# A change to a kernel

A Trainium2 kernel in raw Bass for eight cores. Each change is traced through the code before it is run; then its result is given, and at the end why.

## The inputs

From the reference program:

~~~python
kernel_name = 'mk_seq_postln_d1_jaxref_1024_1dc81e'
def setup_inputs(seed: int = 0):
    np.random.seed(seed)
    _w = jnp.asarray
    def _L0_attn_setup():
        import jax, jax.numpy as jnp
        import numpy as np
        N_HEADS = 16
        CHUNK = 128
        def _phi(x):
            return jax.nn.elu(x) + 1.0
        key = jax.random.key(seed)
        ks = jax.random.split(key, 5)
        d = 1024
        scale = (2.0 / (d + d)) ** 0.5
        W = lambda k: jax.random.normal(k, (d, d), jnp.float32) * scale
        return {'x': jax.random.normal(ks[0], (4, 4096, d), jnp.float32), 'Wq': W(ks[1]), 'bq': jnp.zeros((d,), jnp.float32), 'Wk': W(ks[2]), 'bk': jnp.zeros((d,), jnp.float32), 'Wv': W(ks[3]), 'bv': jnp.zeros((d,), jnp.float32), 'Wo': W(ks[4]), 'bo': jnp.zeros((d,), jnp.float32)}
    _L0_attn_in = _L0_attn_setup()
    def _L0_ffn_setup():
        import jax, jax.numpy as jnp
        import numpy as np
        TOP_K = 2
        key = jax.random.key(seed)
        k1, k2, k3 = jax.random.split(key, 3)
        B, S, H, E = (4, 2048, 1024, 8)
        x = jax.random.normal(k1, (B, S, H), dtype=jnp.float32)
        gate_w = jax.random.normal(k2, (E, H), dtype=jnp.float32) / np.sqrt(H)
        gate_b = jnp.zeros((E,), dtype=jnp.float32)
        expert_w = jax.random.normal(k3, (E, H, H), dtype=jnp.float32) / np.sqrt(H)
        expert_b = jnp.zeros((E, H), dtype=jnp.float32)
        return {'x': x, 'gate_w': gate_w, 'gate_b': gate_b, 'expert_w': expert_w, 'expert_b': expert_b}
    _L0_ffn_in = _L0_ffn_setup()
    _d = {
        "L0_attn_x": _L0_attn_in["x"],
        "L0_attn_Wq": _L0_attn_in["Wq"],
        "L0_attn_bq": _L0_attn_in["bq"],
        "L0_attn_Wk": _L0_attn_in["Wk"],
        "L0_attn_bk": _L0_attn_in["bk"],
        "L0_attn_Wv": _L0_attn_in["Wv"],
        "L0_attn_bv": _L0_attn_in["bv"],
        "L0_attn_Wo": _L0_attn_in["Wo"],
        "L0_attn_bo": _L0_attn_in["bo"],
        "L0_ffn_gate_w": _L0_ffn_in["gate_w"],
        "L0_ffn_gate_b": _L0_ffn_in["gate_b"],
        "L0_ffn_expert_w": _L0_ffn_in["expert_w"],
        "L0_ffn_expert_b": _L0_ffn_in["expert_b"],
    }
    _x0 = _d["L0_attn_x"]
    _d["L0_attn_x"] = jax.random.normal(jax.random.fold_in(jax.random.key(seed), 1), (8, 4096, 1024), dtype=_x0.dtype)
    del _x0
    return _d
~~~

## The kernel

This version passes the check below.

~~~python
import numpy as np
from contextlib import ExitStack
import concourse.bass as bass
import concourse.mybir as mybir
from concourse.bass_utils import run_bass_kernel_spmd
F32 = mybir.dt.float32
BF16 = mybir.dt.bfloat16
I32 = mybir.dt.int32
U32 = mybir.dt.uint32
AF = mybir.ActivationFunctionType
ALU = mybir.AluOpType
AX = mybir.AxisListType
S = 4096
DM = 1024
NE = 8
KB = 8
NCH = 32
NSC = 8
CAP = 4096
NROW = NE * CAP + 128
NT = 39
NDYN = 31
FW = 1048
F_TOK, F_POS, F_GATE = 1040, 1041, 1043
BW = 1056
OOB = 1 << 20
EPS = 1e-5
W_AT = 16512
ORDER = [0, 1, 2, 4, 5, 6, 3, 7]
C_TRI, C_IOTA, C_B16, C_B32, C_P, C_T1 = 0, 128, 144, 160, 176, 177
C_BQ, C_BK, C_BV, C_GB, C_GW, C_TOK = 178, 186, 194, 202, 210, 274
C_N = 306
class Streams:
    def __init__(self, nc, es):
        self.nc = nc
        self.es = es
        self.q = {k: [] for k in ("PE", "DVE", "ACT", "POOL", "SP")}
        self.sem = {}
        self.seen = {k: {} for k in self.q}
    def _sem(self, name):
        if name not in self.sem:
            self.sem[name] = [self.es.enter_context(self.nc.semaphore(name)), 0]
        return self.sem[name]
    def wait(self, eng, *toks):
        for tok in toks:
            if tok is None or tok[1] <= 0:
                continue
            name, val = tok
            if self.seen[eng].get(name, 0) >= val:
                continue
            self.seen[eng][name] = val
            h = self._sem(name)[0]
            self.q[eng].append(lambda e, h=h, v=val: e.wait_ge(h, v))
    def op(self, eng, fn, inc=None, k=1):
        if inc is None:
            self.q[eng].append(fn)
            return None
        s = self._sem(inc)
        s[1] += k
        h = s[0]
        self.q[eng].append(lambda e, fn=fn, h=h, k=k: fn(e).then_inc(h, k))
        return (inc, s[1])
    def last(self, name):
        return (name, self._sem(name)[1])
def build():
    nc = bass.Bass("TRN2", target_bir_lowering=False)
    ext = lambda n, sh, d=F32: nc.dram_tensor(n, sh, d, kind="ExternalInput").ap()
    dx = ext("x", [S, DM])
    dxt = ext("xt", [NSC, 128, KB, 512])
    dw = [ext(n, [128, KB, DM]) for n in ("wq", "wk", "wv", "wo")]
    dew = ext("ew", [NE, 128, KB, DM])
    deb = ext("eb", [NE, DM])
    dbo = ext("bo", [128, DM])
    dcb = ext("cb", [128, C_N])
    dcc = ext("cc", [128, 256])
    dout = nc.dram_tensor("out", [S, DM], F32, kind="ExternalOutput").ap()
    drm = lambda n, sh, d: nc.dram_tensor(n, sh, d, kind="Internal").ap()
    escr = drm("escr", [NE, 128, KB * DM], BF16)
    xs = drm("xs", [NROW, BW], BF16)
    xfd = drm("xfd", [NROW, FW], F32)
    y2d = drm("y2d", [S, DM], F32)
    es = ExitStack()
    sb = lambda n, sh, d: es.enter_context(nc.sbuf_tensor(n, sh, d))
    W = [sb(f"W{k}", [128, 8 * DM], BF16) for k in range(KB)]
    wcol = lambda m, k, c0, n: W[k][:, m * DM + c0: m * DM + c0 + n]
    xt = [[wcol(4, k, j * 512, 512) for k in range(KB)] for j in range(2)]
    qt = [[wcol(5, f, j * 512, 512) for f in range(KB)] for j in range(2)]
    kt = [[wcol(6, f, j * 512, 512) for f in range(KB)] for j in range(2)]
    msc = [[wcol(7, 2 * j + hf, 0, 1024) for hf in range(2)] for j in range(2)]
    attn = [wcol(7, 4 + j, 0, 1024) for j in range(2)]
    attnT = [wcol(7, 6 + j, 0, 1024) for j in range(2)]
    AR = sb("AR", [128, 18144], F32)
    ar_at = [0]
    def area(n, d=F32):
        per = 1 if d == F32 else 2
        lo = ar_at[0] * per
        ar_at[0] += n // per
        return (AR[:] if d == F32 else AR[:].bitcast(d))[:, lo:lo + n]
    vext_t = area(8320, BF16)
    vext = lambda j, c: vext_t[:, j * 4160 + c * 1040: j * 4160 + (c + 1) * 1040]
    tmp = area(2048)
    x0c = [area(1024) for j in range(2)]
    ktm = [area(1024, BF16) for j in range(2)]
    x1b = [area(BW, BF16) for j in range(3)]
    x1T = [area(1024, BF16) for j in range(2)]
    cbc = area(1024)
    S_b = [area(1040, BF16) for j in range(2)]
    xf = [area(FW) for j in range(4)][::-1]
    padt = xf[3]
    ar_end = ar_at[0]
    ar_at[0] = 0
    NXT, NXF, NY = 6, 8, 4
    xTb = [area(1024, BF16) for j in range(NXT)]
    XF = [area(FW) for j in range(NXF)]
    Y = [area(1024) for j in range(NY)]
    xb = [area(1040, BF16) for j in range(2)]
    assert ar_end == 18144 and ar_at[0] <= ar_end - FW
    S_f = sb("S_f", [128, 520], F32)
    cb = sb("cbs", [128, C_N], F32)
    id_b = sb("id_b", [128, 128], BF16)
    stri_b = sb("stri_b", [128, 128], BF16)
    ones_b = sb("ones_b", [128, 128], BF16)
    gw_b = sb("gw_b", [128, 64], BF16)
    eb16 = sb("eb16", [16, 1024], BF16)
    tok_i = sb("tok_i", [128, 32], I32)
    acc16 = [sb(f"acc16{j}", [128, 16], BF16) for j in range(2)]
    lnst = [sb(f"lnst{j}", [128, 12], F32) for j in range(3)]
    mnv = [sb(f"mnv{j}", [128, 2], F32) for j in range(3)]
    rstd = [sb(f"rstd{j}", [128, 1], F32) for j in range(3)]
    nmr = [sb(f"nmr{j}", [128, 1], F32) for j in range(3)]
    epst = sb("epst", [128, 1], F32)
    nht = sb("nht", [128, 1], F32)
    rden = [sb(f"rden{j}", [128, 16], F32) for j in range(2)]
    lg = [sb(f"lg{j}", [128, 8], F32) for j in range(2)]
    ngm = [sb(f"ngm{j}", [128, 1], F32) for j in range(2)]
    eg = [sb(f"eg{j}", [128, 8], F32) for j in range(2)]
    sg = [sb(f"sg{j}", [128, 1], F32) for j in range(2)]
    rg = [sb(f"rg{j}", [128, 1], F32) for j in range(2)]
    t8 = [sb(f"t8{j}", [128, 8], F32) for j in range(2)]
    ix8 = [sb(f"ix8{j}", [128, 8], U32) for j in range(2)]
    ixf = [sb(f"ixf{j}", [128, 2], F32) for j in range(2)]
    oh = [sb(f"oh{j}", [128, 16], BF16) for j in range(2)]
    pr = [sb(f"pr{j}", [128, 16], F32) for j in range(2)]
    wT = [sb(f"wT{j}", [16, 128], BF16) for j in range(2)]
    st16 = lambda i: S_f[:, i * 16:(i + 1) * 16]
    st16i = lambda i: S_f[:].bitcast(I32)[:, i * 16:(i + 1) * 16]
    nf, cum, le, len_, pp, pidx = [st16(i) for i in range(6)]
    ni, nx, up, pad_i = [st16i(i) for i in range(6, 10)]
    ecol, scol = S_f[:, 160:162], S_f[:, 162:164]
    tab = S_f[:].bitcast(I32)[:, 164:168]
    PS = es.enter_context(nc.psum_tensor("PS", [128, 4096], F32))
    PSB = PS[:].bitcast(BF16)
    bank = lambda b, n=512: PS[:, b * 512: b * 512 + n]
    bankb = lambda b: PSB[:, b * 1024:(b + 1) * 1024]
    Q = Streams(nc, es)
    bfree = {b: [] for b in range(8)}
    ring = [0]
    def take():
        b = 4 + ring[0] % 4
        ring[0] += 1
        Q.wait("PE", *bfree[b])
        return b
    def dma(eng, sem, out, in_):
        return Q.op(eng, lambda e: e.dma_start(out, in_), inc=sem, k=16)
    limits = {}
    def limit(e, n):
        if n not in limits:
            r = e.alloc_register(f"limit{n}")
            e.reg_mov(r, n)
            limits[n] = r
        return limits[n]
    def scatter(sem, out, idx, in_, last):
        return Q.op("POOL", lambda e: e.indirect_dma_start(
            out=out, out_offset=bass.IndirectOffsetOnAxis(ap=idx, axis=0),
            in_=in_, in_offset=None, bounds_check=limit(e, last), oob_is_err=False),
            inc=sem, k=16)
    def gather(sem, out, in_, idx, last):
        return Q.op("POOL", lambda e: e.indirect_dma_start(
            out=out, out_offset=None, in_=in_,
            in_offset=bass.IndirectOffsetOnAxis(ap=idx, axis=0),
            bounds_check=limit(e, last), oob_is_err=False), inc=sem, k=16)
    v_cb = dma("SP", "dcb", cb[:], dcb)
    v_bo = dma("SP", "dbo", cbc, dbo)
    dma("POOL", "dcc", id_b[:], dcc[:, 0:128])
    v_cc = dma("POOL", "dcc", stri_b[:], dcc[:, 128:256])
    first = [None] * KB
    for k in range(KB):
        dma("POOL", f"dq{k}", xt[0][k], dxt[0, :, k, :])
        first[k] = dma("POOL", f"dq{k}", wcol(0, k, 0, DM), dw[0][:, k, :])
    xt_tok = {0: None}
    def load_xt(s, free):
        Q.wait("POOL", *free)
        j = s % 2
        for k in range(KB):
            xt_tok[s] = dma("POOL", f"dxt{j}", xt[j][k], dxt[s, :, k, :])
    load_xt(1, [])
    for k in range(KB):
        wk_tok = dma("POOL", "dk", wcol(1, k, 0, DM), dw[1][:, k, :])
    for k in range(KB):
        wv_tok = dma("POOL", "dv", wcol(2, k, 0, DM), dw[2][:, k, :])
    for k in range(KB):
        wo_tok = dma("POOL", "dwo", wcol(3, k, 0, DM), dw[3][:, k, :])
    dma("POOL", "deb", eb16[0:8, :], deb)
    v_eb = dma("POOL", "deb", eb16[8:16, :], deb)
    Q.op("DVE", lambda e: e.memset(vext_t, 1.0), inc="cdv")
    Q.op("DVE", lambda e: e.memset(S_f[:], 0.0), inc="cdv")
    Q.op("DVE", lambda e: e.memset(S_b[0], 0.0), inc="cdv")
    Q.op("DVE", lambda e: e.memset(S_b[1], 0.0), inc="cdv")
    Q.op("DVE", lambda e: e.memset(ones_b[:], 1.0), inc="cdv")
    Q.op("DVE", lambda e: e.memset(epst[:], EPS), inc="cdv")
    Q.op("DVE", lambda e: e.memset(nht[:], -0.5), inc="cdv")
    def make_pad(tile):
        v0 = Q.op("DVE", lambda e: e.memset(tile, 0.0), inc="cdv")
        Q.wait("DVE", v0)
        Q.op("DVE", lambda e: e.memset(tile.bitcast(I32)[:, 512:513], OOB), inc="cdv")
        return Q.op("DVE", lambda e: e.memset(
            tile.bitcast(I32)[:, F_TOK:F_TOK + 1], OOB), inc="cdv")
    v_pad = make_pad(padt)
    for j in range(3):
        v_pad = Q.op("DVE", lambda e, j=j: e.memset(x1b[j][:, 1024:BW], 0.0), inc="cdv")
        v_pad = Q.op("DVE", lambda e, j=j: e.memset(xf[j][:, 1024:FW], 0.0), inc="cdv")
    Q.wait("DVE", v_cb)
    Q.op("DVE", lambda e: e.tensor_copy(gw_b[:], cb[:, C_GW:C_GW + 64]), inc="cdv")
    Q.op("DVE", lambda e: e.tensor_copy(tok_i[:], cb[:, C_TOK:C_TOK + 32]), inc="cdv")
    v_const = Q.op("DVE", lambda e: e.tensor_copy(
        acc16[0][:], cb[:, C_B32:C_B32 + 16]), inc="cdv")
    v_bvb = Q.op("DVE", lambda e: e.tensor_copy(
        x1b[0][:, 0:1024].rearrange("p (k m) -> p k m", m=128),
        cb[:, C_BV:C_BV + 8].unsqueeze(2).broadcast_to([128, 8, 128])), inc="cdv")
    acc_tok = [v_const, None]
    Q.wait("ACT", v_cb)
    Q.wait("PE", v_const, v_cc)
    Q.wait("ACT", v_const)
    Q.wait("POOL", v_const)
    zb0 = padt.bitcast(BF16)[:, 0:BW]
    ini_tok = [None]
    def init_rows(e_i, after):
        r = slice(e_i * CAP, e_i * CAP + 128)
        Q.wait("SP", v_pad, after)
        dma("SP", "dini", xs[r, :], zb0)
        ini_tok[0] = dma("SP", "dini", xfd[r, :], padt)
        xf_free[3] = [ini_tok[0]]
    qt_tok = [[None] * KB, [None] * KB]
    kt_tok = [[None] * KB, [None] * KB]
    qt_free = [[], []]
    kt_free = [[], []]
    v_tok = [[[None, None] for _ in range(4)] for _ in range(2)]
    v_free = [[[] for _ in range(4)] for _ in range(2)]
    et_free = [None, None]
    et_n = [0]
    unit_done = {}
    def unit_mm(s, u, b, k):
        j = s % 2
        if u < 16:
            m, f = u // 8, u % 8
            lt = wcol(m, k, f * 128, 128)
            rh = xt[j][k]
        else:
            c, hh = (u - 16) // 2, u % 2
            lt = xt[j][k][:, c * 128:(c + 1) * 128]
            rh = wcol(2, k, hh * 512, 512)
        return Q.op("PE", lambda e: e.matmul(bank(b), lt, rh, start=(k == 0),
                                             stop=(k == KB - 1)),
                    inc="cpe" if k == KB - 1 else None)
    def unit_out(s, u, b, vpe):
        j = s % 2
        unit_done[(s, u)] = vpe
        if u < 16:
            m, f = u // 8, u % 8
            dst = (qt, kt)[m][j][f]
            bc = cb[:, (C_BQ, C_BK)[m] + f:(C_BQ, C_BK)[m] + f + 1]
            i = et_n[0] % 2
            et_n[0] += 1
            e1 = tmp[:, i * 1024:i * 1024 + 512]
            e2 = tmp[:, i * 1024 + 512:(i + 1) * 1024]
            Q.wait("ACT", vpe, et_free[i])
            Q.op("ACT", lambda e: e.activation(e1, bank(b), AF.Exp, bias=bc), inc="cac")
            va = Q.op("ACT", lambda e: e.activation(e2, bank(b), AF.Relu, bias=bc),
                      inc="cac")
            bfree[b] = [va]
            Q.wait("DVE", va, *(qt_free, kt_free)[m][j])
            vd = Q.op("DVE", lambda e: e.scalar_tensor_tensor(
                dst, e1, 1.0, e2, ALU.min, ALU.add), inc="cdv")
            et_free[i] = vd
            (qt_tok, kt_tok)[m][j][f] = vd
        else:
            c, hh = (u - 16) // 2, u % 2
            dst = vext(j, c)[:, hh * 520:(hh + 1) * 520].rearrange(
                "p (h w) -> p h w", w=65)[:, :, 0:64]
            Q.wait("ACT", vpe, *v_free[j][c])
            va = Q.op("ACT", lambda e: e.activation(
                dst, bank(b).rearrange("p (h w) -> p h w", w=64), AF.Copy), inc="cac")
            bfree[b] = [va]
            v_tok[j][c][hh] = va
    def unit(s, u):
        b = take()
        Q.wait("PE", xt_tok[s])
        vpe = None
        for k in range(KB):
            vpe = unit_mm(s, u, b, k)
        unit_out(s, u, b, vpe)
    done = [None] * 8
    for k in range(KB):
        Q.wait("PE", first[k])
        for i in range(8):
            done[i] = unit_mm(0, i, i, k)
    for i in range(8):
        unit_out(0, i, i, done[i])
    for s, us, tok in ((1, range(0, 8), xt_tok[1]), (0, range(8, 16), wk_tok),
                       (0, range(16, 18), wv_tok)):
        Q.wait("PE", tok)
        for u in us:
            i = u % 8
            Q.wait("PE", *bfree[i])
            for k in range(KB):
                vpe = unit_mm(s, u, i, k)
            unit_out(s, u, i, vpe)
    Id = id_b[:]
    ktm_tok, ktm_free = [None, None], [None, None]
    msc_tok, msc_free = [[None, None], [None, None]], [None, None]
    attn_tok, attn_free = [None, None], [None, None]
    attnT_tok, attnT_free = [None, None], [None, None]
    sb_tok = {}
    sf_tok = [None, None]
    sb_free = [None, None]
    rden_tok = [None, None]
    x0_set, x0_free = {}, [None, None]
    x0_add = {}
    res_tok, bn_tok, ln_tok, x1b_tok = {}, {}, {}, {}
    xf_free = [[], [], [], []]
    x1b_free = [[], [], []]
    x1T_tok, x1T_free = {}, [None, None]
    gate_tok, oh_tok, fac_tok = {}, {}, {}
    small_free = [[], []]
    pos_tok, meta_tok = {}, {}
    oh_free = [[], []]
    def preset_x0(g):
        Q.wait("SP", x0_free[g % 2], c_tok[0])
        x0_set[g] = dma("SP", f"dc{g % 2}", x0c[g % 2], cbc)
    def add_x0(g):
        Q.wait("POOL", x0_set[g])
        x0_add[g] = Q.op("POOL", lambda e: e.dma_start(
            x0c[g % 2], dx[g * 128:(g + 1) * 128, :], accum_op=ALU.add),
            inc=f"dx{g % 2}", k=16)
    def stage_kt(g):
        p, c, j = (g // 4) % 2, g % 4, g % 2
        b = take()
        vpe = None
        for f in range(KB):
            Q.wait("PE", kt_tok[p][f])
            vpe = Q.op("PE", lambda e, f=f: e.transpose(
                bankb(b)[:, f * 128:(f + 1) * 128],
                kt[p][f][:, c * 128:(c + 1) * 128], Id),
                inc="cpe" if f == KB - 1 else None)
        Q.wait("DVE", vpe, ktm_free[j])
        ktm_tok[j] = Q.op("DVE", lambda e: e.tensor_copy(ktm[j], bankb(b)), inc="cdv")
        bfree[b] = [ktm_tok[j]]
    def stage_scores(g):
        p, c, j = (g // 4) % 2, g % 4, g % 2
        done = [None, None]
        for hf in range(2):
            Q.wait("PE", *bfree[2 * hf], *bfree[2 * hf + 1])
            for jj in range(4):
                f = hf * 4 + jj
                Q.wait("PE", qt_tok[p][f], kt_tok[p][f])
                for par in range(2):
                    r = slice(par * 64, par * 64 + 64)
                    cc = slice(c * 128, (c + 1) * 128)
                    o = PS[:, (2 * hf + par) * 512 + jj * 128:
                           (2 * hf + par) * 512 + (jj + 1) * 128]
                    done[hf] = Q.op("PE", lambda e, o=o, r=r, cc=cc, f=f: e.matmul(
                        o, kt[p][f][r, cc], qt[p][f][r, cc], start=True, stop=True),
                        inc="cpe" if (jj, par) == (3, 1) else None)
        for hf in range(2):
            Q.wait("DVE", done[hf], msc_free[j])
            msc_tok[j][hf] = Q.op("DVE", lambda e, hf=hf: e.tensor_tensor(
                msc[j][hf].rearrange("p (h w) -> p h w", w=128),
                PS[:, hf * 1024:(hf + 1) * 1024].rearrange("p (h w) -> p h w", w=128),
                cb[:, C_TRI:C_TRI + 128].unsqueeze(1).broadcast_to([128, 8, 128]),
                ALU.mult), inc="cdv")
            bfree[2 * hf] = bfree[2 * hf + 1] = [msc_tok[j][hf]]
        if c == 3:
            kt_free[p] = [done[1]]
    def stage_numden(g):
        p, c, j = (g // 4) % 2, g % 4, g % 2
        Sb = S_b[(g + 1) % 2]
        vx = vext(p, c)
        if g > 0:
            Q.wait("PE", *sb_tok[g - 1])
        vnd = None
        for hf in range(2):
            Q.wait("PE", msc_tok[j][hf], *v_tok[p][c])
            Q.wait("PE", *bfree[2 * hf], *bfree[2 * hf + 1])
            for jj in range(4):
                f = hf * 4 + jj
                col = (2 * hf + jj // 2) * 512 + (jj % 2) * 130
                qp = qt[p][f][:, c * 128:(c + 1) * 128]
                Q.op("PE", lambda e, col=col, qp=qp, f=f: e.matmul(
                    PS[:, col:col + 130], qp, Sb[:, f * 130:(f + 1) * 130],
                    start=True, stop=False))
                for par in range(2):
                    h = 2 * f + par
                    mc = par * 512 + jj * 128
                    vnd = Q.op("PE", lambda e, col=col, par=par, h=h, mc=mc, hf=hf: e.matmul(
                        PS[:, col + par * 65: col + par * 65 + 65],
                        msc[j][hf][:, mc:mc + 128], vx[:, h * 65:(h + 1) * 65],
                        start=False, stop=(par == 1)),
                        inc="cpe" if (hf, jj, par) == (1, 3, 1) else None)
        msc_free[j] = vnd
        sb_free[(g + 1) % 2] = vnd
        if c == 3:
            qt_free[p] = [vnd]
        num = PS[:, 0:2048].rearrange("p (b w) -> p b w", w=512)[:, :, 0:260].rearrange(
            "p b (h w) -> p b h w", w=65)
        Q.wait("DVE", vnd, rden_tok[j])
        vr = Q.op("DVE", lambda e: e.reciprocal(
            rden[j][:].rearrange("p (b h w) -> p b h w", h=4, w=1),
            num[:, :, :, 64:65]), inc="cdv")
        Q.wait("DVE", vr, attn_free[j])
        vd = Q.op("DVE", lambda e: e.tensor_tensor(
            attn[j].rearrange("p (b h w) -> p b h w", h=4, w=64),
            num[:, :, :, 0:64],
            rden[j][:].rearrange("p (b h w) -> p b h w", h=4, w=1).broadcast_to(
                [128, 4, 4, 64]), ALU.mult), inc="cdv")
        attn_tok[j] = vd
        for b in range(4):
            bfree[b] = [vd]
    def stage_state(g):
        p, c, j = (g // 4) % 2, g % 4, g % 2
        vx = vext(p, c)
        Q.wait("PE", ktm_tok[j], *v_tok[p][c])
        vpe = None
        for hf in range(2):
            b = take()
            for jj in range(4):
                for par in range(2):
                    h = hf * 8 + 2 * jj + par
                    vpe = Q.op("PE", lambda e, b=b, jj=jj, par=par, h=h: e.matmul(
                        PS[par * 64:par * 64 + 64, b * 512 + jj * 65: b * 512 + jj * 65 + 65],
                        ktm[j][:, h * 64:(h + 1) * 64], vx[:, h * 65:(h + 1) * 65],
                        start=True, stop=True),
                        inc="cpe" if (jj, par) == (3, 1) else None)
            sl = slice(hf * 260, hf * 260 + 260)
            Q.wait("DVE", vpe, sf_tok[hf], *(sb_tok[g - 1] if g > 0 else []))
            sf_tok[hf] = Q.op("DVE", lambda e, b=b, sl=sl: e.tensor_tensor(
                S_f[:, sl], bank(b, 260), S_f[:, sl], ALU.add), inc="cdv")
            bfree[b] = [sf_tok[hf]]
        ktm_free[j] = vpe
        v_free[p][c] = [vpe]
        out = []
        for par in range(2):
            r = slice(par * 64, par * 64 + 64)
            Q.wait("ACT", *sf_tok, sb_free[j])
            out.append(Q.op("ACT", lambda e, r=r, par=par: e.activation(
                S_b[j][r, :].rearrange("p (f w) -> p f w", w=130)[:, :, par * 65:par * 65 + 65],
                S_f[r, :].rearrange("p (f w) -> p f w", w=65), AF.Copy), inc="cac"))
        sb_tok[g] = out
    def stage_attnT(g):
        j = g % 2
        b = take()
        Q.wait("PE", attn_tok[j])
        vpe = None
        for f in range(KB):
            vpe = Q.op("PE", lambda e, f=f: e.transpose(
                bankb(b)[:, f * 128:(f + 1) * 128],
                attn[j][:, f * 128:(f + 1) * 128], Id),
                inc="cpe" if f == KB - 1 else None)
        attn_free[j] = vpe
        Q.wait("ACT", vpe, attnT_free[j])
        attnT_tok[j] = Q.op("ACT", lambda e: e.activation(attnT[j], bankb(b), AF.Copy),
                            inc="cac")
        bfree[b] = [attnT_tok[j]]
    def stage_oproj(g):
        j, x, y = g % 2, g % 4, g % 3
        Q.wait("PE", attnT_tok[j], wo_tok)
        vb = None
        for hh in range(2):
            b = take()
            vpe = None
            for k in range(KB):
                vpe = Q.op("PE", lambda e, b=b, k=k, hh=hh: e.matmul(
                    bank(b), attnT[j][:, k * 128:(k + 1) * 128],
                    wcol(3, k, hh * 512, 512),
                    start=(k == 0), stop=(k == KB - 1)),
                    inc="cpe" if k == KB - 1 else None)
            sl = slice(hh * 512, (hh + 1) * 512)
            Q.wait("DVE", vpe, x0_add[g], *xf_free[x])
            vr = Q.op("DVE", lambda e, b=b, sl=sl: e.tensor_tensor(
                xf[x][:, sl], bank(b), x0c[j][:, sl], ALU.add), inc="cdv")
            bfree[b] = [vr]
            Q.wait("DVE", vr)
            vb = Q.op("DVE", lambda e, sl=sl, hh=hh: e.bn_stats(
                lnst[y][:, hh * 6:(hh + 1) * 6], xf[x][:, sl]), inc="cdv")
            x0_free[j] = vr
        attnT_free[j] = vpe
        Q.wait("DVE", vb)
        va = Q.op("DVE", lambda e: e.bn_aggr(mnv[y][:], lnst[y][:]), inc="cdv")
        Q.wait("POOL", va)
        ve = Q.op("POOL", lambda e: e.tensor_tensor(
            rstd[y][:], mnv[y][:, 1:2], epst[:], ALU.add), inc="cpl")
        Q.wait("POOL", ve)
        vp = Q.op("POOL", lambda e: e.tensor_tensor(
            rstd[y][:], rstd[y][:], nht[:], ALU.pow), inc="cpl")
        Q.wait("POOL", vp)
        res_tok[g] = Q.op("POOL", lambda e: e.tensor_scalar(
            nmr[y][:], mnv[y][:, 0:1], rstd[y][:, 0:1], -1.0, ALU.mult, op1=ALU.mult),
            inc="cpl")
    def stage_ln(g):
        x, y, z = g % 4, g % 3, g % 3
        val = xf[x][:, 0:1024]
        Q.wait("ACT", res_tok[g], *x1b_free[z])
        x1b_tok[g] = Q.op("ACT", lambda e: e.activation(
            x1b[z][:, 0:1024], val, AF.Identity, bias=nmr[y][:, 0:1],
            scale=rstd[y][:, 0:1]), inc="cac")
        Q.wait("ACT", x1b_tok[g])
        ln_tok[g] = Q.op("ACT", lambda e: e.activation(
            val, val, AF.Identity, bias=nmr[y][:, 0:1], scale=rstd[y][:, 0:1]),
            inc="cac")
    def stage_x1T(g):
        x, j = g % 3, g % 2
        b = take()
        Q.wait("PE", x1b_tok[g])
        vpe = None
        for f in range(KB):
            vpe = Q.op("PE", lambda e, f=f: e.transpose(
                bankb(b)[:, f * 128:(f + 1) * 128],
                x1b[x][:, f * 128:(f + 1) * 128], Id),
                inc="cpe" if f == KB - 1 else None)
        x1b_free[x] = [vpe]
        Q.wait("ACT", vpe, x1T_free[j])
        x1T_tok[g] = Q.op("ACT", lambda e: e.activation(x1T[j], bankb(b), AF.Copy),
                          inc="cac")
        bfree[b] = [x1T_tok[g]]
    def stage_gate(g):
        j = g % 2
        b = take()
        Q.wait("PE", x1T_tok[g])
        vpe = None
        for k in range(KB):
            vpe = Q.op("PE", lambda e, k=k: e.matmul(
                bank(b, 8), x1T[j][:, k * 128:(k + 1) * 128],
                gw_b[:, k * 8:(k + 1) * 8], start=(k == 0), stop=(k == KB - 1)),
                inc="cpe" if k == KB - 1 else None)
        x1T_free[j] = vpe
        Q.wait("DVE", vpe, *small_free[j])
        vl = Q.op("DVE", lambda e: e.tensor_tensor(
            lg[j][:], bank(b, 8), cb[:, C_GB:C_GB + 8], ALU.add), inc="cdv")
        bfree[b] = [vl]
        Q.wait("DVE", vl)
        vm = Q.op("DVE", lambda e: e.reduce_max(ngm[j][:], lg[j][:], AX.X, negate=True),
                  inc="cdv")
        Q.wait("ACT", vm)
        gate_tok[g] = Q.op("ACT", lambda e: e.activation(
            eg[j][:], lg[j][:], AF.Exp, bias=ngm[j][:, 0:1], accum_out=sg[j][:]),
            inc="cac")
    def stage_top2(g):
        j, x = g % 2, g % 4
        Q.wait("DVE", gate_tok[g])
        vr = Q.op("DVE", lambda e: e.reciprocal(rg[j][:], sg[j][:]), inc="cdv")
        vt = Q.op("DVE", lambda e: e.max(t8[j][:], eg[j][:]), inc="cdv")
        Q.wait("DVE", vr, vt)
        vi = Q.op("DVE", lambda e: e.max_index(ix8[j][:], t8[j][:], eg[j][:]), inc="cdv")
        vg = Q.op("DVE", lambda e: e.tensor_scalar(
            xf[x][:, F_GATE:F_GATE + 2], t8[j][:, 0:2], rg[j][:, 0:1], None, ALU.mult),
            inc="cdv")
        Q.wait("DVE", vi)
        vf = Q.op("DVE", lambda e: e.tensor_copy(ixf[j][:], ix8[j][:, 0:2]), inc="cdv")
        Q.wait("DVE", vf, *oh_free[j])
        vo = Q.op("DVE", lambda e: e.tensor_tensor(
            oh[j][:].rearrange("p (l e) -> p l e", e=8),
            cb[:, C_IOTA:C_IOTA + 16].rearrange("p (l e) -> p l e", e=8),
            ixf[j][:].unsqueeze(2).broadcast_to([128, 2, 8]), ALU.is_equal), inc="cdv")
        oh_tok[g] = vo
        Q.wait("DVE", vo)
        fac_tok[g] = Q.op("DVE", lambda e: e.tensor_tensor(
            xf[x][:, 1024:1040].rearrange("p (l e) -> p l e", e=8),
            oh[j][:].rearrange("p (l e) -> p l e", e=8),
            t8[j][:, 0:2].unsqueeze(2).broadcast_to([128, 2, 8]), ALU.mult), inc="cdv")
        small_free[j] = [fac_tok[g], vg]
    def stage_rank(g):
        j, x = g % 2, g % 4
        b = take()
        Q.wait("PE", oh_tok[g], acc_tok[j])
        Q.op("PE", lambda e: e.matmul(bank(b, 16), stri_b[:], oh[j][:],
                                      start=True, stop=False))
        vpe = Q.op("PE", lambda e: e.matmul(bank(b, 16), ones_b[:], acc16[j][:],
                                            start=False, stop=True), inc="cpe")
        Q.wait("DVE", acc_tok[j], oh_tok[g], acc_free[1 - j])
        acc_tok[1 - j] = Q.op("DVE", lambda e: e.tensor_tensor(
            acc16[1 - j][:], acc16[j][:], oh[j][:], ALU.add), inc="cdv")
        acc_free[j] = vpe
        Q.wait("DVE", vpe, meta_tok[g])
        vp = Q.op("DVE", lambda e: e.tensor_tensor(
            pr[j][:], bank(b, 16), oh[j][:], ALU.mult), inc="cdv")
        bfree[b] = [vp]
        oh_free[j] = [vpe]
        Q.wait("DVE", vp)
        vq = Q.op("DVE", lambda e: e.tensor_reduce(
            ixf[j][:], pr[j][:].rearrange("p (l e) -> p l e", e=8), AX.X, ALU.add),
            inc="cdv")
        Q.wait("DVE", vq)
        pos_tok[g] = Q.op("DVE", lambda e: e.tensor_copy(
            xf[x].bitcast(I32)[:, F_POS:F_POS + 2], ixf[j][:]), inc="cdv")
    def stage_meta(g):
        x, z = g % 4, g % 3
        Q.wait("POOL", *xf_free[x])
        Q.op("POOL", lambda e: e.tensor_copy(
            xf[x].bitcast(I32)[:, F_TOK:F_TOK + 1], tok_i[:, g:g + 1]), inc="cpl")
        Q.wait("POOL", *x1b_free[z])
        meta_tok[g] = Q.op("POOL", lambda e: e.tensor_copy(
            x1b[z].bitcast(I32)[:, 512:513], tok_i[:, g:g + 1]), inc="cpl")
    def stage_scatter(g):
        x, z = g % 4, g % 3
        xi = xf[x].bitcast(I32)
        Q.wait("POOL", ini_tok[0], pos_tok[g], x1b_tok[g], meta_tok[g])
        v1 = scatter(f"dsb{z}", xs, xi[:, F_POS + 1:F_POS + 2], x1b[z], NE * CAP - 1)
        Q.wait("POOL", ln_tok[g], fac_tok[g])
        v2 = scatter(f"dsf{x}", xfd, xi[:, F_POS:F_POS + 1], xf[x], NE * CAP - 1)
        x1b_free[z] = x1b_free[z] + [v1]
        xf_free[x] = [v1, v2]
    acc_free = [None, None]
    cast_n = [0]
    def cast_expert(n):
        for _ in range(n):
            i = cast_n[0]
            if i >= NE * KB:
                return
            cast_n[0] += 1
            e_i, k = i // KB, i % KB
            dma("POOL", "des", escr[e_i, :, k * 1024:(k + 1) * 1024], dew[e_i, :, k, :])
    c_tok = [None]
    def make_c():
        Q.wait("PE", v_bvb, wo_tok)
        Q.wait("DVE", v_bo)
        vd = None
        for hh in range(2):
            b = take()
            for k in range(KB):
                vpe = Q.op("PE", lambda e, b=b, k=k, hh=hh: e.matmul(
                    bank(b), x1b[0][:, k * 128:(k + 1) * 128],
                    wcol(3, k, hh * 512, 512),
                    start=(k == 0), stop=(k == KB - 1)),
                    inc="cpe" if k == KB - 1 else None)
            sl = slice(hh * 512, (hh + 1) * 512)
            Q.wait("DVE", vpe)
            vd = Q.op("DVE", lambda e, b=b, sl=sl: e.tensor_tensor(
                cbc[:, sl], bank(b), cbc[:, sl], ALU.add), inc="cdv")
            bfree[b] = [vd]
        x1b_free[0] = [vpe]
        c_tok[0] = vd
    def units_of(g):
        s, c = g // 4, g % 4
        out = [(s, 18 + 2 * c), (s, 19 + 2 * c)] if c < 3 else []
        if s + 1 < NSC:
            out += ([(s + 1, 4 * c + i) for i in range(4)] if s else
                    [(s + 1, 8 + 2 * c + i) for i in range(2)])
            if c == 3:
                out += [(s + 1, 16), (s + 1, 17)]
        return out
    w_tok = {}
    def load_w(e_i, c0=0, n=DM):
        for k in range(KB):
            w_tok[e_i] = dma("SP", f"dw{e_i}", wcol(e_i, k, c0, n),
                             escr[e_i, :, k * DM + c0:k * DM + c0 + n])
    def load_experts(g):
        pe = Q.last("cpe")
        if g == NCH - 5:
            Q.wait("SP", Q.last("des"), pe)
            load_w(0)
        if g == NCH - 4:
            load_w(1)
        if g == NCH - 3:
            for e_i in (4, 5, 6):
                load_w(e_i, 0, 512)
        if g == NCH - 2:
            Q.wait("SP", unit_done[(NSC - 1, 23)])
            load_w(2)
            load_w(4, 512, 512)
        if g == NCH - 1:
            Q.wait("SP", sb_free[NCH % 2])
            for e_i in (5, 6):
                load_w(e_i, 512, 512)
        if g == NCH:
            Q.wait("SP", attnT_free[(NCH - 1) % 2])
            for e_i in (3, 7):
                load_w(e_i)
    for g in range(NCH + 3):
        s, c = g // 4, g % 4
        on = lambda n: 0 <= g - n < NCH
        units = iter(units_of(g) if on(0) else [])
        def nxt():
            for su in units:
                unit(*su)
                return
        late = g >= NCH - 4
        if on(1) and g >= NCH:
            stage_attnT(g - 1)
        if on(2):
            stage_ln(g - 2)
            stage_meta(g - 2)
        if on(3):
            stage_top2(g - 3)
        if on(1) and g >= NCH:
            stage_oproj(g - 1)
        if on(0):
            stage_kt(g)
            stage_scores(g)
        if g < 2:
            for e_i in range(5 * g, min(5 * g + 5, NE + 1)):
                init_rows(e_i, msc_tok[g % 2][1])
        if not late:
            nxt()
            if on(3):
                stage_rank(g - 3)
        if on(1) and g < NCH:
            stage_attnT(g - 1)
        nxt()
        if late:
            nxt()
        if on(2):
            stage_x1T(g - 2)
        if on(3):
            if late:
                stage_rank(g - 3)
            stage_scatter(g - 3)
        if on(0) and g > 0:
            add_x0(g)
        if on(0):
            stage_numden(g)
        nxt()
        if on(0) and g < NCH - 1:
            stage_state(g)
        if on(1) and g < NCH:
            stage_oproj(g - 1)
        if g == 0:
            make_c()
        nxt()
        if on(2):
            stage_gate(g - 2)
        nxt()
        nxt()
        if on(0) and c == 2 and s + 2 < NSC:
            load_xt(s + 2, [unit_done[(s, 23)]])
        if g == 0:
            preset_x0(0)
            add_x0(0)
        if g + 1 < NCH:
            preset_x0(g + 1)
        if on(0) and g >= 2:
            cast_expert(3)
        load_experts(g)
    assert cast_n[0] == NE * KB
    b = take()
    Q.wait("PE", acc_tok[NCH % 2])
    vt = Q.op("PE", lambda e: e.matmul(bank(b, 16), ones_b[:], acc16[NCH % 2][:],
                                       start=True, stop=True), inc="cpe")
    def dve(fn, *toks):
        Q.wait("DVE", *toks)
        return Q.op("DVE", fn, inc="cdv")
    Q.wait("DVE", *sb_tok[NCH - 2])
    P1 = cb[:, C_P:C_P + 1]
    B16 = cb[:, C_B16:C_B16 + 16]
    v3 = lambda t_: t_.rearrange("p (l e) -> p l e", e=8)
    v = dve(lambda e: e.tensor_tensor(nf, bank(b, 16), B16, ALU.subtract), vt)
    bfree[b] = [v]
    v_nf = v
    v = dve(lambda e: e.tensor_scalar(ni, nf, 1.0, -1.0, ALU.max, op1=ALU.add), v)
    v = dve(lambda e: e.tensor_scalar(nx, ni, 7, None, ALU.arith_shift_right), v)
    v_nx = v
    v = dve(lambda e: e.tensor_copy(v3(cum)[:, :, 0:1], v3(nx)[:, :, 0:1]), v)
    for i in range(1, 8):
        v = dve(lambda e, i=i: e.tensor_tensor(
            v3(cum)[:, :, i:i + 1], v3(cum)[:, :, i - 1:i], v3(nx)[:, :, i:i + 1],
            ALU.add), v)
    v = dve(lambda e: e.tensor_scalar(le, cum, P1, None, ALU.is_le), v)
    v1 = dve(lambda e: e.tensor_reduce(ecol, v3(le), AX.X, ALU.add), v)
    v = dve(lambda e: e.tensor_tensor(len_, le, nx, ALU.mult), v)
    v = dve(lambda e: e.tensor_reduce(scol, v3(len_), AX.X, ALU.add), v)
    v = dve(lambda e: e.tensor_scalar(
        scol, scol, -128.0, cb[:, C_T1:C_T1 + 1], ALU.mult, op1=ALU.add), v)
    v = dve(lambda e: e.scalar_tensor_tensor(
        scol, ecol, float(CAP), scol, ALU.mult, ALU.add), v, v1)
    dve(lambda e: e.tensor_scalar(tab[:, 0:2], scol, float(NE * CAP), None, ALU.min), v)
    v_tab = dve(lambda e: e.tensor_scalar(
        tab[:, 2:4], ecol, 7.0, float(DM), ALU.min, op1=ALU.mult), v1)
    v = dve(lambda e: e.tensor_scalar(up, nf, 127.0, None, ALU.add), v_nf)
    v = dve(lambda e: e.tensor_scalar(
        up, up, 7, 7, ALU.arith_shift_right, op1=ALU.logical_shift_left), v)
    v1 = dve(lambda e: e.tensor_scalar(pp, nf, P1, None, ALU.add), v_nf)
    v = dve(lambda e: e.tensor_tensor(pidx, pp, up, ALU.is_ge), v, v1)
    v1 = dve(lambda e: e.tensor_tensor(pp, pp, B16, ALU.add), v)
    v = dve(lambda e: e.scalar_tensor_tensor(
        pidx, nf, 128.0, pidx, ALU.is_lt, ALU.add), v)
    v_pi = dve(lambda e: e.scalar_tensor_tensor(
        pad_i, pidx, float(OOB), pp, ALU.mult, ALU.add), v, v1)
    Q.wait("DVE", *xf_free[0])
    v_pad = make_pad(xf[0])
    Q.wait("POOL", v_pi, v_pad)
    zb = xf[0].bitcast(BF16)[:, 0:BW]
    for e_i in range(NE):
        v_padn = scatter("dpn", xs, pad_i[:, 8 + e_i:9 + e_i], zb, NE * CAP - 1)
    tk = [ix8[j][:].bitcast(I32)[:, i:i + 1] for j in range(2) for i in range(3)]
    for name in ("dsb0", "dsb1", "dsb2", "dini"):
        Q.wait("SP", Q.last(name))
    for name in ("dsf0", "dsf1", "dsf2", "dsf3"):
        Q.wait("ACT", Q.last(name))
    Q.wait("ACT", Q.last("cpe"), Q.last("cpl"), Q.last("cdv"))
    fA = [Q.last(n) for n in ("dsf0", "dsf1", "dsf2", "dsf3", "cac", "cdv", "cpl")]
    xT_free = [[] for _ in range(NXT)]
    pair_free = {i: bfree[2 * i] + bfree[2 * i + 1] for i in range(4)}
    names = [0]
    def value(e, ap, top):
        names[0] += 1
        r = e.alloc_register(f"v{names[0]}")
        e.reg_load(r, ap)
        return e.snap(r, donate=True, min_val=0, max_val=top)
    def drop(e, exprs):
        vals = e.get_value_cache()
        for x in exprs:
            e.free_register(vals.lookup(x).val)
    def at_row(e, t, col, width, size, fn, start=0):
        if t < 8:
            r = ORDER[t] * CAP
            return fn(slice(r, r + 128))
        v = value(e, tab[t - 8:t - 7, col:col + 1], NE * CAP)
        ins = fn(bass.ds(v, 128))
        x = v * width + start if start else v * width
        drop(e, [x * size, x] + ([v * width] if start else []) + [v])
        return ins
    ring_of = lambda t, lst: (t if lst else t + NT) % NXT
    xT_tok = {}
    def expert_mm(t, lst, pi):
        i = ring_of(t, lst)
        Q.wait("PE", *pair_free[pi])
        Q.wait("PE", xT_tok[(t, lst)])
        if lst == 1:
            if t < 8:
                Q.wait("PE", w_tok[ORDER[t]])
        else:
            Q.wait("PE", wT_tok[t])
        if t >= 8:
            Q.wait("PE", v_tab)
        def run(e):
            v = None
            if t >= 8:
                v = value(e, tab[t - 8:t - 7, 2 + lst:3 + lst], 7 * DM)
            mm = None
            for hh in range(0 if lst else 2):
                e.matmul(bank(2 * pi + hh), wT[t % 2][:], eb16[:, hh * 512:hh * 512 + 512],
                         start=True, stop=False)
            for c in range(16):
                k, hh = c // 2, c % 2
                w = (wcol(ORDER[t], k, hh * 512, 512) if t < 8 else
                     W[k][:, bass.ds(v + hh * 512 if hh else v, 512)])
                mm = e.matmul(bank(2 * pi + hh), xTb[i][:, k * 128:(k + 1) * 128], w,
                              start=(lst == 1 and k == 0), stop=(k == KB - 1))
                if t >= 8:
                    x = v + 512 if hh else v
                    drop(e, [x * 2 + (W_AT + k * 16384)])
            if t >= 8:
                drop(e, [(v + 512) * 2, v + 512, v * 2, v])
            return mm
        vpe = Q.op("PE", run, inc="cpe")
        xT_free[i] = [vpe]
        return vpe
    y2_tok = [None] * NY
    tk_tok, tk_free = {}, [[] for _ in tk]
    def load_second(t):
        i = ring_of(t, 1)
        Q.wait("SP", *xT_free[i])
        if t >= 8:
            Q.wait("SP", v_tab, v_padn)
        xT_tok[(t, 1)] = Q.op("SP", lambda e: at_row(
            e, t, 1, BW, 2, lambda rows: e.dma_start_transpose(
                xTb[i].rearrange("p (k m) -> p k m", m=128), xs[rows, 0:1024])),
            inc=f"dT{i}", k=16)
        n = t % len(tk)
        Q.wait("SP", *tk_free[n])
        tk_tok[t] = Q.op("SP", lambda e: at_row(
            e, t, 1, BW // 2, 4, lambda rows: e.dma_start(
                tk[n], xs.bitcast(I32)[rows, 512:513],
                allow_slow_non_contiguous=True), 512), inc=f"dtk{n}", k=16)
    xf_tok, xf_out = {}, [None] * NXF
    def load_first(t):
        i = t % NXF
        Q.wait("SP", *fA, xf_out[i])
        if t >= 8:
            Q.wait("SP", v_tab, v_padf)
        xf_tok[t] = Q.op("SP", lambda e: at_row(
            e, t, 0, FW, 4, lambda rows: e.dma_start(XF[i], xfd[rows, :])),
            inc=f"df{i}", k=16)
    AHEAD, AHEADF = 5, 6
    for t in range(AHEAD):
        load_second(t)
    for t in range(NT):
        if t + AHEAD < NT:
            load_second(t + AHEAD)
        elif t + AHEAD - NT < AHEADF:
            load_first(t + AHEAD - NT)
        pi, i = t % 4, t % NY
        vpe = expert_mm(t, 1, pi)
        Q.wait("ACT", vpe, y2_tok[i])
        va = Q.op("ACT", lambda e, pi=pi, i=i: e.activation(
            Y[i], PS[:, pi * 1024:(pi + 1) * 1024], AF.Copy), inc="cac")
        pair_free[pi] = [va]
        Q.wait("POOL", va, tk_tok[t])
        y2_tok[i] = scatter(f"dy{i}", y2d, tk[t % len(tk)], Y[i], S - 1)
        tk_free[t % len(tk)] = [y2_tok[i]]
        if 4 <= t < 4 + NE:
            v_padf = scatter("dpf", xfd, pad_i[:, t - 4:t - 3], xf[0], NE * CAP - 1)
    for t in range(AHEAD, AHEADF):
        load_first(t)
    g_tok, g_free = {}, [None] * NY
    Q.wait("POOL", *y2_tok)
    xb_tok, xb_free = {}, [None, None]
    wT_tok = {}
    tb_free = pair_free[3]
    def gather_y2(t):
        i = t % NY
        Q.wait("POOL", xf_tok[t], g_free[i])
        g_tok[t] = gather(f"dg{i}", Y[i], y2d,
                          XF[t % NXF].bitcast(I32)[:, F_TOK:F_TOK + 1], S - 1)
    def cast_first(t):
        j = t % 2
        Q.wait("ACT", xf_tok[t], xb_free[j])
        xb_tok[t] = Q.op("ACT", lambda e: e.activation(
            xb[j], XF[t % NXF][:, 0:1040], AF.Copy), inc="cac")
    def turn_first(t):
        nonlocal tb_free
        j, i = t % 2, ring_of(t, 0)
        Q.wait("PE", xb_tok[t], *tb_free)
        Q.op("PE", lambda e: e.transpose(bankb(7)[0:16, 0:128], xb[j][:, 1024:1040], Id))
        for k in range(KB):
            vpe = Q.op("PE", lambda e, k=k: e.transpose(
                bankb(6)[:, k * 128:(k + 1) * 128], xb[j][:, k * 128:(k + 1) * 128], Id),
                inc="cpe" if k == KB - 1 else None)
        xb_free[j] = vpe
        Q.wait("ACT", vpe, *xT_free[i])
        xT_tok[(t, 0)] = Q.op("ACT", lambda e: e.activation(
            xTb[i], bankb(6), AF.Copy), inc="cac")
        Q.wait("DVE", vpe, *xT_free[ring_of(t - 2, 0)])
        wT_tok[t] = Q.op("DVE", lambda e: e.tensor_copy(
            wT[j][:], bankb(7)[0:16, 0:128]), inc="cdv")
        tb_free = [xT_tok[(t, 0)], wT_tok[t]]
    def put_out(t, vo):
        i = t % NXF
        Q.wait("POOL", vo)
        xf_out[i] = scatter(f"do{i}", dout, XF[i].bitcast(I32)[:, F_TOK:F_TOK + 1],
                            XF[i][:, 0:1024], S - 1)
    st_free = [None] * 3
    Q.wait("PE", v_eb)
    for t in range(3):
        gather_y2(t)
    cast_first(0)
    cast_first(1)
    turn_first(0)
    vn = None
    for t in range(NT + 1):
        if t + AHEADF < NT:
            load_first(t + AHEADF)
        if t + 3 < NT:
            gather_y2(t + 3)
        if t + 1 < NT:
            turn_first(t + 1)
        if t + 2 < NT:
            cast_first(t + 2)
        if t > 0:
            x, val = (t - 1) % 3, XF[(t - 1) % NXF][:, 0:1024]
            Q.wait("ACT", vn)
            vo = Q.op("ACT", lambda e, x=x, val=val: e.activation(
                val, val, AF.Identity, bias=nmr[x][:, 0:1], scale=rstd[x][:, 0:1]),
                inc="cac")
            st_free[x] = vo
            put_out(t - 1, vo)
        if t == NT:
            break
        pi, i, j, x = t % 3, t % NXF, t % NY, t % 3
        val = XF[i][:, 0:1024]
        vpe = expert_mm(t, 0, pi)
        Q.wait("DVE", g_tok[t], xf_tok[t], xb_tok[t])
        v1 = Q.op("DVE", lambda e, i=i, j=j, val=val: e.scalar_tensor_tensor(
            val, Y[j], XF[i][:, F_GATE + 1:F_GATE + 2], val, ALU.mult, ALU.add), inc="cdv")
        g_free[j] = v1
        Q.wait("DVE", vpe, v1)
        v2 = Q.op("DVE", lambda e, i=i, pi=pi, val=val: e.scalar_tensor_tensor(
            val, PS[:, pi * 1024:(pi + 1) * 1024], XF[i][:, F_GATE:F_GATE + 1], val,
            ALU.mult, ALU.add), inc="cdv")
        pair_free[pi] = [v2]
        Q.wait("DVE", v2, st_free[x])
        for hh in range(2):
            vb = Q.op("DVE", lambda e, i=i, x=x, hh=hh: e.bn_stats(
                lnst[x][:, hh * 6:(hh + 1) * 6], XF[i][:, hh * 512:(hh + 1) * 512]),
                inc="cdv")
        Q.wait("DVE", vb)
        va = Q.op("DVE", lambda e, x=x: e.bn_aggr(mnv[x][:], lnst[x][:]), inc="cdv")
        Q.wait("POOL", va, st_free[x])
        ve = Q.op("POOL", lambda e, x=x: e.tensor_tensor(
            rstd[x][:], mnv[x][:, 1:2], epst[:], ALU.add), inc="cpl")
        Q.wait("POOL", ve)
        vr = Q.op("POOL", lambda e, x=x: e.tensor_tensor(
            rstd[x][:], rstd[x][:], nht[:], ALU.pow), inc="cpl")
        Q.wait("POOL", vr)
        vn = Q.op("POOL", lambda e, x=x: e.tensor_scalar(
            nmr[x][:], mnv[x][:, 0:1], rstd[x][:, 0:1], -1.0, ALU.mult, op1=ALU.mult),
            inc="cpl")
    for i in range(NXF):
        Q.wait("POOL", Q.last(f"do{i}"))
    with nc.Block() as block:
        @block.tensor
        def _(eng):
            for f in Q.q["PE"]:
                f(eng)
        @block.vector
        def _(eng):
            for f in Q.q["DVE"]:
                f(eng)
        @block.scalar
        def _(eng):
            for f in Q.q["ACT"]:
                f(eng)
        @block.gpsimd
        def _(eng):
            for f in Q.q["POOL"]:
                f(eng)
        @block.sync
        def _(eng):
            for f in Q.q["SP"]:
                f(eng)
    es.close()
    return nc
def _prep_shared(inputs):
    f = np.float32
    a = lambda n: np.asarray(inputs[n], f)
    blk = lambda w: np.ascontiguousarray(w.T.reshape(KB, 128, DM).transpose(1, 0, 2))
    ew = a("L0_ffn_expert_w")
    cb = np.zeros((128, C_N), f)
    p = np.arange(128)
    cb[:, C_TRI:C_TRI + 128] = np.triu(np.ones((128, 128)))
    cb[:, C_IOTA:C_IOTA + 16] = np.tile(np.arange(8), 2)
    cb[:, C_B16:C_B16 + 16] = np.tile(np.arange(8) * CAP, 2)
    cb[:, C_B32:C_B32 + 16] = np.tile(np.arange(8) * (CAP // 128), 2)
    cb[:, C_P] = p
    cb[:, C_T1] = 128 * (p + 1)
    cb[:, C_BQ:C_BQ + 8] = a("L0_attn_bq").reshape(KB, 128).T
    cb[:, C_BK:C_BK + 8] = a("L0_attn_bk").reshape(KB, 128).T
    cb[:, C_BV:C_BV + 8] = a("L0_attn_bv").reshape(KB, 128).T
    cb[:, C_GB:C_GB + 8] = a("L0_ffn_gate_b")[None, :]
    cb[:, C_GW:C_GW + 64] = a("L0_ffn_gate_w").T.reshape(KB, 128, NE).transpose(
        1, 0, 2).reshape(128, 64)
    cb[:, C_TOK:C_TOK + 32] = np.arange(S).reshape(32, 128).T
    return {
        "wq": blk(a("L0_attn_Wq")), "wk": blk(a("L0_attn_Wk")),
        "wv": blk(a("L0_attn_Wv")), "wo": blk(a("L0_attn_Wo")),
        "ew": np.stack([blk(ew[i]) for i in range(NE)]),
        "eb": np.ascontiguousarray(a("L0_ffn_expert_b")),
        "bo": np.ascontiguousarray(np.broadcast_to(a("L0_attn_bo"), (128, DM))),
        "cb": cb,
        "cc": np.concatenate([np.eye(128, dtype=f),
                              np.triu(np.ones((128, 128), f), 1)], axis=1),
    }
def kernel(**inputs):
    x = np.asarray(inputs["L0_attn_x"], np.float32)
    sh = _prep_shared(inputs)
    nc = build()
    in_maps = []
    for i in range(8):
        m = dict(sh)
        m["x"] = np.ascontiguousarray(x[i])
        m["xt"] = np.ascontiguousarray(
            x[i].T.reshape(KB, 128, NSC, 512).transpose(2, 1, 0, 3))
        in_maps.append(m)
    res = run_bass_kernel_spmd(nc, in_maps, core_ids=list(range(8)))
    return np.stack([res.results[i]["out"] for i in range(8)], axis=0)
~~~

## The check

Each version is built for the chip and then run in the instruction-level simulator with its race detector on. The run must end, and the outputs must be finite and agree with the reference within bounds. A version can fail by a data race, a semaphore race, a deadlock, NaN or inf, wrong values, a read of memory that it has not written, or a refusal by the build. The simulator fills memory that was never written with NaN and refuses most reads of bytes that still belong to an earlier tile.

## Change 1, to the kernel above

~~~diff
--- before.py
+++ after.py
@@ -663,13 +663,13 @@
             w_tok[e_i] = dma("SP", f"dw{e_i}", wcol(e_i, k, c0, n),
                              escr[e_i, :, k * DM + c0:k * DM + c0 + n])
     def load_experts(g):
-        pe = Q.last("cpe")
+        if g == NCH - 6:
+            Q.wait("SP", Q.last("des"), unit_done[(NSC - 1, 7)])
+            load_w(0)
         if g == NCH - 5:
-            Q.wait("SP", Q.last("des"), pe)
-            load_w(0)
+            Q.wait("SP", unit_done[(NSC - 1, 15)], Q.last("cpe"))
+            load_w(1)
         if g == NCH - 4:
-            load_w(1)
-        if g == NCH - 3:
             for e_i in (4, 5, 6):
                 load_w(e_i, 0, 512)
         if g == NCH - 2:
@@ -680,10 +680,6 @@
             Q.wait("SP", sb_free[NCH % 2])
             for e_i in (5, 6):
                 load_w(e_i, 512, 512)
-        if g == NCH:
-            Q.wait("SP", attnT_free[(NCH - 1) % 2])
-            for e_i in (3, 7):
-                load_w(e_i)
     for g in range(NCH + 3):
         s, c = g // 4, g % 4
         on = lambda n: 0 <= g - n < NCH
@@ -802,9 +798,6 @@
     tk = [ix8[j][:].bitcast(I32)[:, i:i + 1] for j in range(2) for i in range(3)]
     for name in ("dsb0", "dsb1", "dsb2", "dini"):
         Q.wait("SP", Q.last(name))
-    for name in ("dsf0", "dsf1", "dsf2", "dsf3"):
-        Q.wait("ACT", Q.last(name))
-    Q.wait("ACT", Q.last("cpe"), Q.last("cpl"), Q.last("cdv"))
     fA = [Q.last(n) for n in ("dsf0", "dsf1", "dsf2", "dsf3", "cac", "cdv", "cpl")]
     xT_free = [[] for _ in range(NXT)]
     pair_free = {i: bfree[2 * i] + bfree[2 * i + 1] for i in range(4)}
@@ -889,14 +882,20 @@
         xf_tok[t] = Q.op("SP", lambda e: at_row(
             e, t, 0, FW, 4, lambda rows: e.dma_start(XF[i], xfd[rows, :])),
             inc=f"df{i}", k=16)
-    AHEAD, AHEADF = 5, 6
+    AHEAD, AHEADF = 6, 6
+    Q.wait("SP", attnT_free[(NCH - 1) % 2], pos_tok[NCH - 1])
     for t in range(AHEAD):
         load_second(t)
+    for e_i in (3, 7):
+        load_w(e_i)
+    for name in ("dsf0", "dsf1", "dsf2", "dsf3"):
+        Q.wait("ACT", Q.last(name))
+    Q.wait("ACT", Q.last("cpe"), Q.last("cpl"), Q.last("cdv"))
     for t in range(NT):
         if t + AHEAD < NT:
             load_second(t + AHEAD)
-        elif t + AHEAD - NT < AHEADF:
-            load_first(t + AHEAD - NT)
+        if t >= 12 and t % 4 == 0 and (t - 12) // 4 < AHEADF:
+            load_first((t - 12) // 4)
         pi, i = t % 4, t % NY
         vpe = expert_mm(t, 1, pi)
         Q.wait("ACT", vpe, y2_tok[i])
@@ -906,10 +905,9 @@
         Q.wait("POOL", va, tk_tok[t])
         y2_tok[i] = scatter(f"dy{i}", y2d, tk[t % len(tk)], Y[i], S - 1)
         tk_free[t % len(tk)] = [y2_tok[i]]
-        if 4 <= t < 4 + NE:
-            v_padf = scatter("dpf", xfd, pad_i[:, t - 4:t - 3], xf[0], NE * CAP - 1)
-    for t in range(AHEAD, AHEADF):
-        load_first(t)
+        if t >= 10 and t % 3 == 1 and (t - 10) // 3 < NE:
+            e_i = (t - 10) // 3
+            v_padf = scatter("dpf", xfd, pad_i[:, e_i:e_i + 1], xf[0], NE * CAP - 1)
     g_tok, g_free = {}, [None] * NY
     Q.wait("POOL", *y2_tok)
     xb_tok, xb_free = {}, [None, None]
~~~

### Trace

1. The hunks, in order.
 - `load_experts`: `load_w(0)` moves to g=26 behind `des` and `unit_done[(7,7)]`; `load_w(1)` moves to g=27 behind `unit_done[(7,15)]` and the last `cpe`; the half loads of 4, 5, 6 move to g=28; the g=32 branch (experts 3 and 7) goes.
 - The ACT waits on `dsf*`, `cpe`, `cpl`, `cdv` move below the first second-choice loads.
 - `AHEAD` goes from 5 to 6. SP gains a wait on `attnT_free[1]` and `pos_tok[31]`, and `load_w(3)`, `load_w(7)` follow the six starting loads. Touched: `xTb`, `tk`, `dT*`, `dtk*`.
 - `load_first(0..5)` is issued at t=12,16,...,32; touched: `XF`, `df*`.
 - The `dpf` scatters go to t=10,13,...,31, and the trailing loop of `load_first` is removed.

2. Does `load_w(0)` at g=26 overwrite Wq too early? `wcol(0,k,...)` is read only by units u<8. For s=6, `units_of` gives (7,0..3) at g=24 and (7,4..7) at g=25. `unit_done[(7,7)]` therefore exists at g=26 and names the last reader; matmuls complete in program order. The casts run three per g from g=2, so 64 are issued by g=23, and `Q.last("des")` is the complete total. Both sides are ordered.

3. `load_w(1)` at g=27: units are (7,12..15),(7,16),(7,17), and six `nxt()` calls issue all six in that trip. (7,15) is the last reader of Wk, and its token is set before `load_experts(27)`. Does the SP wait on `cpe` block something PE needs? `preset_x0(28)` is queued on SP ahead of it, so PE's trip 27 needs nothing behind that wait.

4. The halves of 4, 5, 6 at g=28 land in `xt[0]`, `qt[0]`, `kt[0]`. Super-chunk 7 uses slot 1; slot 0 is last read in trips 24 to 27 (scores, transposes and `numden` of g=27). The SP wait at g=27 on `Q.last("cpe")` is taken after all of trip 27 is queued, so it covers them. SP executes its waits in order.

5. Experts 3 and 7 overwrite Wo, `msc`, `attn`, `attnT`. The removed wait on `attnT_free[(NCH-1)%2]` reappears before the six loads, and `oproj(31)` is the last PE reader of Wo and `attnT`; the readers of `msc` and `attn` are earlier on PE. This location is ordered.

6. The six starting `load_second` calls write `xTb[0..5]`, words 0 to 3071 of `AR`, over `vext_t`. The PE readers of `vext_t` precede `oproj(31)`. `tk` lies in `ix8`, whose last DVE accesses precede `pos_tok[31]`. The `xs` rows are covered by the retained SP waits on `dsb*` and `dini`. The first fill of the ring is therefore clean.

7. Now the steady state with `AHEAD = 6`. The ring is `NXT = 6`, and `ring_of(t, 1)` is t % 6. The loop body first runs `load_second(t + AHEAD)`, then `vpe = expert_mm(t, 1, pi)`. Only `expert_mm` sets `xT_free[i] = [vpe]`. Does the load for t+6 wait for the reader of tile t?
 - t=0: `load_second(6)` has i = 0. `Q.wait("SP", *xT_free[0])` sees `[]`, so no wait is queued. The transpose DMA writes `xTb[0]` while tile 0 sits there, and `expert_mm(0)` is recorded only afterwards.
 - t=6: `load_second(12)`, i = 0, waits for the token of `expert_mm(0)`, while tile 6 is the live occupant, to be read by `expert_mm(6)`.
 - t=32: `load_second(38)`, i = 2, waits for `expert_mm(26)`, whereas tile 32 is live.
 With the former 5, `load_second(t+5)` used slot (t-1)%6, whose token came from `expert_mm(t-1)` one trip before. The six-ahead distance consumes the spare slot.

8. Can another SP wait supply the missing order? Between `load_second(0)` and `load_second(6)`, SP holds loads 1 to 5, their `tk` loads and 16 `load_w` DMAs. The waits in that span are empty (`xT_free`, `tk_free`), and tile 6 is below 8, so not even `v_tab` is waited on. Nothing on SP waits on `dT0` or on PE's tile-0 matmuls. The Trainium skill's DMA page states that two DMAs through the same engine are not ordered in their writes; the completion semaphore is the order available. So `load_second(6)` is unordered against the write of `load_second(0)` and against PE's reads of `xTb[0]`.

9. The same off-by-one hits `tk`: it has six entries, n = t % 6, and `tk_free[n]` is set after the scatter later in the trip. `load_second(6)` rewrites `tk[0]` with no wait while the POOL scatter of tile 0 is to read it as its index.

10. Semaphores: `dT0` goes to 16 for tile 0 and 32 for tile 6. PE waits for 16 while both DMAs can be in flight, and the skill's DMA page warns that early engine completions of the later transfer can fill that count. This is a semaphore race too, a consequence of the same missing wait.

11. Remaining places. The moved ACT waits keep their position in the ACT stream, since only SP work lies between. `load_first(0..5)` needs rows of the first tiles only; it waits on `fA`, and `XF` ends at word 11456, below `xf[0]` at 17096. The pad scatters at t=10 to 31 number eight; `v_padf` exists before `load_first(8)` in the last phase, and `load_first(6)`, `(7)` do not need it. No cycle appears: the faulty load waits for too little, never for a later event.

12. Ranking: the overwrite of `xTb[0]` at the first trip, unordered with the earlier DMA write and with PE's reads, is present on every schedule and is met at the second-choice phase's start. The `tk` overwrite and the `dT0`/`dtk0` count race accompany it; wrong values would follow if nothing stopped the run. The forecast is a data race, with a semaphore race as the nearest alternative.

Verdict before the run: it fails with a data race (chance of passing: 3 in 100).

### Result

The version failed with a data race.

~~~text
RaceCondition: Single-core race (core 0)
WRITE(AR) without proper synchronization with prior op READ(AR) which is PE instruction #4931, but this WRITE is only synchronized with PE instructions through #4928. The current op is SDMA packets on HWDGE queue of SP (qSPDynamicHW) engines 0,1,2,3,4,5,6,7,8,9,10,11,12,13,14,15 (#152 on engine 0).
Prior Instruction I-5579 :  PE Matmult out=[dt.float32@PS_set+512:[[4096, 128], [1, 512]]] in=[dt.bfloat16@W0_set+512:[[8192, 128], [1, 512]], dt.bfloat16@AR_set:[[36288, 128], [1, 128]]] start_tensor_calc=True stop_tensor_calc=False tile_size=(128, 128) tile_position=(0, 0) 
Current Instruction I-15260 :  SP DmaTransposeAnt out=[dt.bfloat16@AR_set:[[36288, 128], [128, 8], [1, 128]]] in=[dt.bfloat16@xs_set+12976128:[[1056, 128], [1, 1024]]] tile_src_rows=16 tile_src_cols=128  update:S[dT0]+=16
~~~

## Trying a fix

Step 7 found it: the write from `xs_set+12976128` (row 12288, expert 3) is `load_second(6)`; PE #4931 is `expert_mm(0)` reading `xTb[0]`, while the write is ordered only through #4928. The repair must queue each load after its slot's `expert_mm` and scatter; this also cures step 9's `tk`.

~~~diff
--- before.py
+++ after.py
@@ -893,6 +893,4 @@
     Q.wait("ACT", Q.last("cpe"), Q.last("cpl"), Q.last("cdv"))
     for t in range(NT):
-        if t + AHEAD < NT:
-            load_second(t + AHEAD)
         if t >= 12 and t % 4 == 0 and (t - 12) // 4 < AHEADF:
             load_first((t - 12) // 4)
@@ -906,4 +904,6 @@
         y2_tok[i] = scatter(f"dy{i}", y2d, tk[t % len(tk)], Y[i], S - 1)
         tk_free[t % len(tk)] = [y2_tok[i]]
+        if t + AHEAD < NT:
+            load_second(t + AHEAD)
         if t >= 10 and t % 3 == 1 and (t - 10) // 3 < NE:
             e_i = (t - 10) // 3
~~~

At the end of trip t, `xT_free` and `tk_free` hold tile t's tokens, so the load of t+6 waits for the right readers, and the `dT` and `dtk` counts are consumed first. `AHEAD = 6` and the six starting loads stay. SP now waits for PE and POOL work that needs only earlier SP loads, so no cycle forms. The remaining risk is a fault hidden in the earlier expert loads or `load_first` calls, whose waits look sufficient. Chance of passing: 88 in 100.

The patched version passed the check.

The run confirms that the slot's reload waits for its readers and that no second fault shows; the patched version was not run on a chip. The patch cures the fault and keeps the six starting loads, but from tile 6 on each reload waits as with five ahead. In the forecast, "needs only earlier SP loads" is false: `expert_mm` also waits for `pair_free` and `v_tab`, neither of which needs a later SP load.

## Why change 1 failed

The deciding rule comes from the code: a wait on a list is fixed when it is recorded, so a reload waits only for a reader recorded before it. Both rings, `xTb` and `tk`, need this. Before the change, `AHEAD = 5` met the rule: the slot's reader and its scatter had been recorded one trip earlier. A chip could be harmed, depending on timing: the engines are unsynchronised, and a semaphore is what orders a DMA.

The trace in hindsight. The forecast of a data race was right. Step 7 decided it by running t=0, and step 8 showed that no other SP wait closes the gap; both hold.

The `tk[0]` overwrite of step 9 and the `dT0` count race of step 10 follow from the same distance; no run reported them. The patched version has neither: `load_second(6)` is recorded at the end of trip 0 and waits for `expert_mm(0)`, which itself waited for `dT0`, and `tk_free[0]` already holds tile 0's scatter. The patched version keeps the earlier weight loads and the later pad scatters, and the pass supports steps 2 to 6 and 11 in the simulator only.

To carry over. When a prefetch distance is raised or a reload is moved, run the first wrap by hand: where the reader of the tile now in the slot is on another engine, as here, the reload must be ordered after it by its own wait or by an earlier one on its queue, and a wait on a list that is fixed when it is recorded, as here, can name only a reader already recorded. Check every ring the load fills, here `xTb` and `tk`.
